# A change to a kernel

A Trainium2 kernel in Tile for eight cores. Each change is traced through the code before it is run; then its result is given, and at the end why.

## The inputs

From the reference program:

~~~python
kernel_name = 'mk_decoder_postln_d1_seqx_r4_0f1b91'
~~~

The reference program's inputs, by name, type and shape, before any split over the cores:

~~~text
x: bfloat16 [16, 256, 512]
ctx_2048: bfloat16 [16, 256, 512]
L0_attn_Wq: bfloat16 [512, 2048]
L0_attn_bq: bfloat16 [2048]
L0_attn_Wk: bfloat16 [512, 512]
L0_attn_bk: bfloat16 [512]
L0_attn_Wv: bfloat16 [512, 512]
L0_attn_bv: bfloat16 [512]
L0_attn_Wo: bfloat16 [2048, 512]
L0_attn_bo: bfloat16 [512]
L0_xattn_w: bfloat16 [512]
L0_xattn_u: bfloat16 [512]
L0_ffn_W: bfloat16 [512, 512]
L0_ffn_bias: bfloat16 [512]
L0_ffn_rw1: bfloat16 [64, 512]
L0_ffn_rb1: bfloat16 [64]
L0_ffn_rw2: bfloat16 [32, 64]
L0_ffn_rb2: bfloat16 [32]
L0_ffn_A: bfloat16 [16, 16, 512]
L0_ffn_B: bfloat16 [16, 512, 16]
L0_ffn_gates: bfloat16 [16]
~~~

## The kernel

This version passes the check below.

~~~python
import numpy as np
import ml_dtypes
import concourse.bass as bass
from concourse import mybir
from concourse.kernels.custom_comms.mesh import tile_mesh_allgather_device
BF = mybir.dt.bfloat16
F = mybir.dt.float32
U32 = mybir.dt.uint32
A = mybir.ActivationFunctionType
OP = mybir.AluOpType
RG = [list(range(8))]
SH = ("core_a", "core_b", "hbm")
H, HKV, D, G = 16, 4, 128, 4
SCALE = 0.25
EPS = 1e-5
SAFE = 2.0 ** 60
def input_shard_spec():
    return {"x": (SH, None, None), "ctx_2048": (SH, None, None)}
def _consts():
    d = np.arange(128)
    eye = np.eye(128)
    theta = 1.0 / 10000.0 ** (np.arange(0, 128, 2, dtype=np.float64) / 128)
    ang = np.arange(256)[None, :] * np.repeat(theta, 2)[:, None]
    sgn = np.where(d % 2 == 0, -1.0, 1.0)[:, None]
    e0 = np.zeros((128, 128))
    e0[0, :] = 1.0
    iota = np.broadcast_to(np.repeat(np.arange(16), 16)[None, :], (128, 256))
    return np.concatenate([eye, e0, np.cos(ang), sgn * np.sin(ang), iota],
                          axis=1).astype(ml_dtypes.bfloat16)
def kernel(tc, ins, outs):
    nc = tc.nc
    V, S, T, P, SY = nc.vector, nc.scalar, nc.tensor, nc.gpsimd, nc.sync
    with tc.sbuf_pool(name="cst", bufs=1) as cs, tc.sbuf_pool(name="wk", bufs=2) as wk, \
            tc.sbuf_pool(name="act", bufs=3) as ac, \
            tc.psum_pool(name="mm", bufs=3) as pm, tc.psum_pool(name="po", bufs=2) as po, \
            tc.psum_pool(name="tp", bufs=2) as tpp, tc.psum_pool(name="ch", bufs=1) as pch:
        S.preload_act_table_set("natural_log_exp_and_others")
        warm = cs.tile([128, 512], BF, name="warm")
        V.memset(warm[:], 0.0)
        csa = cs.tile([128, 256], BF, name="csa")
        csb = cs.tile([128, 768], BF, name="csb")
        tabs = nc.inline_tensor(_consts(), name="tables")
        SY.dma_start(out=csa[:], in_=tabs[:, 0:256])
        xT = cs.tile([128, 4, 512], BF, name="xT")
        wk_s = cs.tile([128, 4, 512], BF, tag="sA", name="wk_s")
        wk_d = ins["L0_attn_Wk"][:].rearrange("(n p) c -> p n c", p=128)
        SY.dma_start(out=wk_s[:, :, 0:256], in_=wk_d[:, :, 0:256])
        SY.dma_start_transpose(out=xT[:, :, 0:256], in_=ins["x"][0])
        SY.dma_start(out=wk_s[:, :, 256:512], in_=wk_d[:, :, 256:512])
        SY.dma_start_transpose(out=xT[:, :, 256:512], in_=ins["x"][1])
        vec = cs.tile([32, 128], BF, name="vec")
        P.memset(vec[:], 0.0)
        P.dma_start(out=vec[16:20, :], in_=ins["L0_attn_bk"][:].rearrange("(h d) -> h d", d=128))
        P.dma_start(out=vec[0:16, :], in_=ins["L0_attn_bq"][:].rearrange("(h d) -> h d", d=128))
        P.dma_start(out=vec[20:24, :], in_=ins["L0_xattn_w"][:].rearrange("(h d) -> h d", d=128))
        P.dma_start(out=vec[24:28, :], in_=ins["L0_xattn_u"][:].rearrange("(h d) -> h d", d=128))
        P.dma_start(out=vec[28:29, 0:64], in_=ins["L0_ffn_rb1"][:].unsqueeze(0))
        wv_s = cs.tile([128, 4, 512], BF, tag="sB", name="wv_s")
        SY.dma_start(out=wv_s[:], in_=ins["L0_attn_Wv"][:].rearrange("(n p) c -> p n c", p=128))
        SY.dma_start(out=csb[:], in_=tabs[:, 256:1024])
        bvr = cs.tile([128, 512], BF, name="bvr")
        P.dma_start(out=bvr[:], in_=ins["L0_attn_bv"][:].unsqueeze(0).to_broadcast([128, 512]))
        bor = cs.tile([128, 512], BF, name="bor")
        P.dma_start(out=bor[:], in_=ins["L0_attn_bo"][:].unsqueeze(0).to_broadcast([128, 512]))
        rowb = cs.tile([128, 512], BF, name="rowb")
        V.memset(rowb[:], 0.0)
        P.dma_start(out=rowb[0:1, :], in_=ins["L0_ffn_bias"][:].unsqueeze(0))
        rw2 = cs.tile([32, 64], BF, name="rw2")
        P.dma_start(out=rw2[:], in_=ins["L0_ffn_rw2"][:])
        rg = cs.tile([128, 2, 16], BF, name="rg")
        P.dma_start(out=rg[64:65, 0, :], in_=ins["L0_ffn_rb2"][0:16].unsqueeze(0))
        P.dma_start(out=rg[64:65, 1, :], in_=ins["L0_ffn_gates"][:].unsqueeze(0))
        wq_s = cs.tile([128, 4, 4, 512], BF, tag="bA", name="wq_s")
        for g in range(4):
            SY.dma_start(out=wq_s[:, g], in_=ins["L0_attn_Wq"][:, g * 512:(g + 1) * 512].rearrange("(n p) c -> p n c", p=128))
        wo_s = cs.tile([128, 16, 512], BF, tag="bB", name="wo_s")
        xn = cs.tile([128, 4, 512], BF, name="xn")
        vT = cs.tile([128, 4, 512], BF, name="vT")
        wT = cs.tile([128, 4, 512], BF, name="wT")
        aT = cs.tile([128, 4, 256], BF, name="aT")
        r1T = cs.tile([128, 4, 64], BF, name="r1T")
        bsb = cs.tile([128, 16, 4, 16], BF, name="bsb")
        def wo_load(q):
            SY.dma_start(out=wo_s[:, q * 4:(q + 1) * 4, :], in_=ins["L0_attn_Wo"][q * 512:(q + 1) * 512, :].rearrange("(n p) c -> p n c", p=128))
        def late_loads(k):
            if k == -1:
                SY.dma_start(out=xn[:], in_=ins["x"][:].flatten_outer_dims().rearrange("(n p) c -> p n c", p=128))
            elif k in (2, 3):
                wo_load(k * 2 - 4)
                wo_load(k * 2 - 3)
            elif k == 4:
                SY.dma_start_transpose(out=vT[:], in_=ins["ctx_2048"][:].flatten_outer_dims())
            elif k == 5:
                SY.dma_start_transpose(out=wT[:], in_=ins["L0_ffn_W"][:])
            elif k == 6:
                SY.dma_start_transpose(out=r1T[:], in_=ins["L0_ffn_rw1"][:])
                SY.dma_start_transpose(out=aT[:], in_=ins["L0_ffn_A"][:].flatten_outer_dims())
            elif k == 7:
                SY.dma_start(out=bsb[:], in_=ins["L0_ffn_B"][:].rearrange("e (p j) r -> p e j r", j=4))
        def ix(t, i):
            if isinstance(i, int):
                return t[:, i]
            v = t[:, bass.ds(i, 1)]
            names = " ".join("abcd"[:len(v.shape) - 2])
            return v.rearrange(f"p o {names} -> p (o {names.split()[0]}) {' '.join(names.split()[1:])}")
        eye, e0 = (csa[:, i * 128:(i + 1) * 128] for i in range(2))
        cosb, sgnb = (csb[:, 256 * i:256 * (i + 1)] for i in range(2))
        iota = csb[:, 512:768]
        def rep(tab, n):
            return tab.unsqueeze(1).to_broadcast([128, n, 256])
        def mm(shape=(128, 512), dt=F):
            return pm.tile(list(shape), dt, tag="mm", name="mm")
        def ch(shape=(128, 512), dt=F):
            return pch.tile(list(shape), dt, tag="ch", name="ch")
        wp = mm()
        for i in range(10):
            T.matmul(wp[:], lhsT=warm[:, 0:128], rhs=warm[:], start=(i == 0), stop=(i == 9))
        epst = cs.tile([128, 1], F, name="epst")
        V.memset(epst[:], EPS)
        vp = tpp.tile([128, 32], BF, tag="tp", name="vp")
        T.transpose(vp[:], vec[:], eye[0:32, 0:32])
        vc = cs.tile([128, 32], F, name="vc")
        V.tensor_copy(out=vc[:], in_=vp[:])
        cn = cs.tile([128, 4], F, name="cn")
        V.tensor_tensor(out=cn[:], in0=vc[:, 20:24], in1=vc[:, 24:28], op=OP.add)
        V.tensor_scalar(out=cn[:], in0=cn[:], scalar1=-1.0, scalar2=None, op0=OP.mult)
        kr = cs.tile([128, 4, 512], BF, name="kr")
        def swapped(dst, src):
            SY.dma_start(out=dst[0:128:2], in_=src[1:128:2])
            return SY.dma_start(out=dst[1:128:2], in_=src[0:128:2]).ins
        def rope(out, src, sw):
            V.tensor_tensor(out=out, in0=src[:], in1=rep(cosb, 4), op=OP.mult)
            V.tensor_tensor(out=sw[:], in0=sw[:], in1=rep(sgnb, 4), op=OP.mult)
            return V.tensor_tensor(out=out, in0=out, in1=sw[:], op=OP.add).ins
        def proj(b, lhs, bias):
            qb = ac.tile([128, 4, 256], BF, tag="qb", name="qb")
            qw = ac.tile([128, 4, 256], BF, tag="qw", name="qw")
            for jp in range(2):
                p = mm((128, 2, 256))
                for jj in range(2):
                    j = jp * 2 + jj
                    for c in range(4):
                        T.matmul(p[:, jj, :], lhsT=lhs(c, j), rhs=xT[:, c, b * 256:(b + 1) * 256], start=(c == 0), stop=(c == 3))
                    S.activation(out=qb[:, j, :], in_=p[:, jj, :], func=A.Identity, bias=vc[:, bias + j:bias + j + 1])
            return qb, qw, swapped(qw, qb)
        def kproj(b):
            kb, kw, last = proj(b, lambda c, j: wk_s[:, c, j * 128:(j + 1) * 128], 16)
            rope(kr[:, :, b * 256:(b + 1) * 256], kb, kw)
            return last
        va = cs.tile([128, 4, 4, 130], BF, name="va")
        P.memset(va[:, :, :, 128:130], 1.0)
        def vproj(tt):
            p = mm()
            for c in range(4):
                T.matmul(p[:], lhsT=xT[:, c, tt * 128:(tt + 1) * 128], rhs=wv_s[:, c, :], start=(c == 0), stop=(c == 3))
            V.tensor_tensor(out=va[:, tt, :, 0:128], in0=p[:].rearrange("p (j d) -> p j d", j=4),
                            in1=bvr[:].rearrange("p (j d) -> p j d", j=4), op=OP.add)
        bp = cs.tile([128, 2, 128, 4], BF, name="bp")
        r2 = cs.tile([128, 16], BF, name="r2")
        hs = [cs.tile([128, 128], BF, name=f"hs{k}") for k in range(2)]
        def prep_ffn():
            for hf in range(2):
                tp = tpp.tile([128, 4, 128], BF, tag="tp", name="tpB")
                for o4 in range(4):
                    src = wk.tile([128, 128], BF, tag="bsrc", name="bsrc")
                    P.tensor_copy(out=src[:].rearrange("p (e r) -> p e r", r=16), in_=bsb[:, hf * 8:(hf + 1) * 8, o4, :])
                    T.transpose(tp[:, o4, :], src[:], eye)
                S.activation(out=bp[:, hf].rearrange("p a j -> p j a"), in_=tp[:], func=A.Copy)
            tp = tpp.tile([64, 32], BF, tag="tp", name="tpR")
            T.transpose(tp[:], rw2[:], eye[0:32, 0:32])
            P.memset(r2[64:128, :], 0.0)
            V.tensor_copy(out=r2[0:64, :], in_=tp[:, 0:16])
            V.tensor_tensor(out=r2[64:65, :], in0=rg[64:65, 0, :], in1=rg[64:65, 1, :], op=OP.add)
            for k in range(2):
                P.memset(hs[k][64:128, :], 0.0)
                P.memset(hs[k][64:65, :], 1.0)
        qr = cs.tile([128, 8, 4, 256], BF, name="qr")
        mark = {}
        def qproj(b, g):
            qb, qw, last = proj(b, lambda c, j: wq_s[:, g, c, j * 128:(j + 1) * 128], g * 4)
            with tc.issue_after(last):
                late_loads(b * 4 + g)
            mark[b, g] = rope(qr[:, b * 4 + g], qb, qw)
        on = cs.tile([128, 4, 16, 128], BF, name="on")
        rl = cs.tile([128, 2, 4, 2, 4], F, name="rl")
        oTs = {}
        def attn(b, g):
            P0 = ac.tile([128, 4, 256], BF, tag="P0", name="P0", bufs=2)
            P1 = ac.tile([128, 4, 128], BF, tag="P1", name="P1", bufs=2)
            q = qr[:, b * 4 + g]
            s0 = b * 256
            for jp in range(2):
                p = mm((128, 2, 256))
                for jj in range(2):
                    T.matmul(p[:, jj], lhsT=kr[:, jp * 2 + jj, s0:s0 + 128], rhs=q[:, jp * 2 + jj, :], start=True, stop=True)
                S.activation(out=P0[:, jp * 2:jp * 2 + 2, :], in_=p[:], func=A.Exp, scale=SCALE)
            P.affine_select(out=P0[:, :, 0:128], in_=P0[:, :, 0:128], pattern=[[0, 4], [1, 128]], compare_op=OP.is_ge, fill=0.0, base=0, channel_multiplier=-1)
            p = mm((128, 4, 128))
            for j in range(4):
                T.matmul(p[:, j], lhsT=kr[:, j, s0 + 128:s0 + 256], rhs=q[:, j, 128:256], start=True, stop=True)
            S.activation(out=P1[:], in_=p[:], func=A.Exp, scale=SCALE)
            P.affine_select(out=P1[:], in_=P1[:], pattern=[[0, 4], [1, 128]], compare_op=OP.is_ge, fill=0.0, base=0, channel_multiplier=-1)
            for th in range(2):
                if g == 0:
                    oTs[b * 2 + th] = ac.tile([128, 16, 128], BF, tag="oT", name="oT")
                for jp in range(2):
                    o = po.tile([128, 2, 256], F, tag="o", name="o")
                    for jj in range(2):
                        j = jp * 2 + jj
                        T.matmul(o[:, jj, 0:129], lhsT=P0[:, j, th * 128:(th + 1) * 128], rhs=va[:, b * 2, j, 0:129], start=True, stop=(th == 0))
                        if th == 1:
                            T.matmul(o[:, jj, 0:129], lhsT=P1[:, j, :], rhs=va[:, b * 2 + 1, j, 0:129], start=False, stop=True)
                    r = rl[:, b, g, th, jp * 2:jp * 2 + 2]
                    V.reciprocal(r, o[:, :, 128])
                    V.tensor_tensor(out=on[:, b * 2 + th, g * 4 + jp * 2:g * 4 + jp * 2 + 2, :], in0=o[:, :, 0:128],
                                    in1=r.unsqueeze(2).to_broadcast([128, 2, 128]), op=OP.mult)
                SY.dma_start_transpose(out=oTs[b * 2 + th][:, g * 4:g * 4 + 4, :],
                                       in_=on[:, b * 2 + th, g * 4:g * 4 + 4, :].rearrange("p h d -> p (h d)"))
        def slow_attn(b, g):
            q = ix(qr, b * 4 + g)
            for th in range(2):
                ns = th + 1
                ss = ac.tile([128, 4, 256], F, tag="ss", name="ss", bufs=1)
                for st in range(ns):
                    p = ch((128, 4, 128))
                    for j in range(4):
                        T.matmul(p[:, j], lhsT=q[:, j, th * 128:(th + 1) * 128], rhs=kr[:, j, bass.ds(b * 256 + st * 128, 128)],
                                 start=True, stop=True)
                    S.activation(out=ss[:, :, st * 128:(st + 1) * 128], in_=p[:], func=A.Copy, scale=SCALE)
                diag = ss[:, :, th * 128:(th + 1) * 128]
                P.affine_select(out=diag, in_=diag, pattern=[[0, 4], [-1, 128]], compare_op=OP.is_ge, fill=-1e30, base=0, channel_multiplier=1)
                mx = ac.tile([128, 4], F, tag="mx", name="mx", bufs=1)
                V.tensor_reduce(out=mx[:], in_=ss[:, :, 0:ns * 128], axis=mybir.AxisListType.X, op=OP.max)
                V.tensor_tensor(out=ss[:, :, 0:ns * 128], in0=ss[:, :, 0:ns * 128],
                                in1=mx[:].unsqueeze(2).to_broadcast([128, 4, ns * 128]), op=OP.subtract)
                pn = ac.tile([128, 4, 256], BF, tag="P0", name="pn", bufs=2)
                S.activation(out=pn[:, :, 0:ns * 128], in_=ss[:, :, 0:ns * 128], func=A.Exp)
                pt = ac.tile([128, 2, 4, 128], BF, tag="qb", name="pt")
                for st in range(ns):
                    tp = tpp.tile([128, 4, 128], BF, tag="tp", name="tps")
                    for j in range(4):
                        T.transpose(tp[:, j, :], pn[:, j, st * 128:(st + 1) * 128], eye)
                    V.tensor_copy(out=pt[:, st], in_=tp[:])
                for jp in range(2):
                    o = po.tile([128, 2, 256], F, tag="o", name="os")
                    for jj in range(2):
                        j = jp * 2 + jj
                        for st in range(ns):
                            T.matmul(o[:, jj, 0:129], lhsT=pt[:, st, j, :], rhs=ix(va, b * 2 + st)[:, j, 0:129],
                                     start=(st == 0), stop=(st == ns - 1))
                    r = ac.tile([128, 2], F, tag="rs", name="rs", bufs=1)
                    V.reciprocal(r[:], o[:, :, 128])
                    V.tensor_tensor(out=on[:, bass.ds(b * 2 + th, 1), bass.ds(g * 4 + jp * 2, 2), :].rearrange("p o j d -> p (o j) d"),
                                    in0=o[:, :, 0:128], in1=r[:].unsqueeze(2).to_broadcast([128, 2, 128]), op=OP.mult)
        def softmax_flag():
            flat = rl[:].rearrange("p a b c d -> p (a b c d)")
            ex = wk.tile([128, 2], F, tag="ex", name="ex")
            V.tensor_reduce(out=ex[:, 0:1], in_=flat, axis=mybir.AxisListType.X, op=OP.max)
            V.tensor_reduce(out=ex[:, 1:2], in_=flat, axis=mybir.AxisListType.X, op=OP.min)
            bad = wk.tile([128, 2], BF, tag="bad", name="bad")
            V.tensor_scalar(out=bad[:, 0:1], in0=ex[:, 0:1], scalar1=SAFE, scalar2=None, op0=OP.is_gt)
            V.tensor_scalar(out=bad[:, 1:2], in0=ex[:, 1:2], scalar1=1.0 / SAFE, scalar2=None, op0=OP.is_lt)
            bads = wk.tile([128, 8, 2], BF, tag="bads", name="bads")
            tile_mesh_allgather_device(tc, bads[:], bad[:], "R p f -> S p R f", replica_groups=RG)
            return bads
        def flag_value(bads):
            pf = ch((1, 16))
            T.matmul(pf[:], lhsT=va[:, 0, 0, 128:129], rhs=bads[:].rearrange("p r f -> p (r f)"), start=True, stop=True)
            fl = wk.tile([1, 1], F, tag="fl", name="fl")
            V.tensor_reduce(out=fl[:], in_=pf[:], axis=mybir.AxisListType.X, op=OP.add)
            fi = wk.tile([1, 1], mybir.dt.int32, tag="flag", name="flag")
            V.tensor_copy(out=fi[:], in_=fl[:])
            return nc.values_load(fi[0:1, 0:1], min_val=0, max_val=2048)
        def ln(ps, out, fast=False):
            st = wk.tile([128, 6], F, tag="st", name="st")
            mv = wk.tile([128, 2], F, tag="mv", name="mv")
            V.bn_stats(out=st[:], in_=ps)
            V.bn_aggr(out=mv[:], in_=st[:])
            lv = wk.tile([128, 1], F, tag="lv", name="lv")
            S.activation(out=lv[:], in_=mv[:, 1:2], func=A.Ln, bias=epst[:])
            rs = wk.tile([128, 1], F, tag="rs", name="rs")
            S.activation(out=rs[:], in_=lv[:], func=A.Exp, scale=-0.5)
            if fast:
                V.tensor_scalar(out=out, in0=ps, scalar1=mv[:, 0:1], scalar2=rs[:], op0=OP.subtract, op1=OP.mult)
            else:
                nm = wk.tile([128, 1], F, tag="nm", name="nm")
                V.scalar_tensor_tensor(out=nm[:], in0=mv[:, 0:1], scalar=-1.0, in1=rs[:], op0=OP.mult, op1=OP.mult)
                S.activation(out=out, in_=ps, func=A.Identity, scale=rs[:], bias=nm[:])
        x1a = cs.tile([128, 4, 512], BF, tag="sA", name="x1a")
        x1Ta = cs.tile([128, 4, 4, 128], BF, name="x1Ta")
        def attn_mm(tt, wo=None):
            fast = wo is None
            wo = wo_s if fast else wo
            p = mm()
            T.matmul(p[:], lhsT=eye, rhs=ix(xn, tt), start=True, stop=False)
            if fast:
                oT = oTs[tt]
            else:
                oT = ac.tile([128, 16, 128], BF, tag="oT", name="oTs")
                for q in range(2):
                    tp = tpp.tile([128, 8, 128], BF, tag="tp", name="tpo")
                    for i in range(8):
                        T.transpose(tp[:, i, :], ix(on, tt)[:, q * 8 + i, :], eye)
                    S.activation(out=oT[:, q * 8:q * 8 + 8, :], in_=tp[:], func=A.Copy)
            for h in range(16):
                T.matmul(p[:], lhsT=oT[:, h, :], rhs=wo[:, h, :], start=False, stop=(h == 15))
            return p
        def attn_ln(tt, p):
            x1 = ix(x1a, tt)
            ln(p[:], x1, fast=isinstance(tt, int) and tt == 3)
            tp = tpp.tile([128, 4, 128], BF, tag="tp", name="tpx")
            for c in range(4):
                T.transpose(tp[:, c, :], x1[:, c * 128:(c + 1) * 128], eye)
            if isinstance(tt, int) and tt < 2:
                S.activation(out=ix(x1Ta, tt), in_=tp[:], func=A.Copy)
            else:
                V.tensor_copy(out=ix(x1Ta, tt), in_=tp[:])
        def attn_out(tt):
            attn_ln(tt, attn_mm(tt))
        prev = {}
        x2a = cs.tile([128, 4, 512], BF, tag="sB", name="x2a")
        x2 = [x2a[:, tt, :] for tt in range(4)]
        x2T = [cs.tile([128, 4, 128], BF, name=f"x2T_{tt}") for tt in range(4)]
        def wkv(tt):
            b, th = tt // 2, tt % 2
            o_ = wk.tile([128, 4, 129], F, tag="ob", name="ob")
            p_ = wk.tile([128, 4, 129], BF, tag="pb", name="pb")
            q_ = wk.tile([128, 4, 129], BF, tag="qbs", name="qbs")
            a2 = wk.tile([128, 4, 129], F, tag="a2", name="a2")
            e2 = wk.tile([128, 4, 129], BF, tag="e2", name="e2")
            ev = wk.tile([128, 4, 129], BF, tag="ev", name="ev")
            P.memset(a2[:, :, 0:1], 0.0)
            for t_, init, pv in zip((o_, ev, e2), (-1e38, 0.0, 0.0), prev.get(b, (None,) * 3)):
                if th == 0:
                    P.memset(t_[:, :, 0:1], init)
                else:
                    P.tensor_copy(out=t_[:, :, 0:1], in_=pv[:, :, 128:129])
            prev[b] = (o_, p_, q_)
            k = x1Ta[:, tt]
            v = vT[:, :, tt * 128:(tt + 1) * 128]
            dl = wk.tile([128, 4, 128], F, tag="dl", name="dl")
            gg = wk.tile([128, 4, 128], F, tag="gg", name="gg")
            ff = wk.tile([128, 4, 128], BF, tag="ff", name="ff")
            t1 = wk.tile([128, 4, 128], BF, tag="t1", name="t1")
            t2 = wk.tile([128, 4, 128], BF, tag="t2", name="t2")
            lt = wk.tile([128, 4, 128], F, tag="lt", name="lt")
            rc = wk.tile([128, 4, 128], BF, tag="rc", name="rc")
            y = wk.tile([128, 4, 128], BF, tag="y", name="y")
            nh = 2
            VP = P if tt < 2 else V
            w_ = 4 // nh
            for hh in range(nh):
                cc = slice(hh * w_, (hh + 1) * w_)
                for c in range(hh * w_, (hh + 1) * w_):
                    V.tensor_tensor_scan(out=o_[:, c, 1:129], data0=k[:, c, :], data1=vc[:, 20 + c:21 + c].to_broadcast([128, 128]),
                                         initial=o_[:, c, 0:1], op0=OP.max, op1=OP.add)
                VP.tensor_tensor(out=dl[:, cc], in0=k[:, cc], in1=o_[:, cc, 0:128], op=OP.subtract)
                S.activation(out=a2[:, cc, 1:129], in_=dl[:, cc], func=A.Exp, scale=-1.0)
                VP.tensor_scalar(out=gg[:, cc], in0=dl[:, cc], scalar1=0.0, scalar2=None, op0=OP.min)
                S.activation(out=e2[:, cc, 1:129], in_=gg[:, cc], func=A.Exp)
                for c in range(hh * w_, (hh + 1) * w_):
                    S.activation(out=ff[:, c, :], in_=dl[:, c, :], func=A.Exp, scale=-1.0, bias=cn[:, c:c + 1])
            for hh in range(nh):
                cc = slice(hh * w_, (hh + 1) * w_)
                def flat(t_):
                    return t_[:, cc].rearrange("p c t -> p (c t)")
                V.tensor_scalar(out=a2[:, cc, 1:129], in0=a2[:, cc, 1:129], scalar1=1.0, scalar2=None, op0=OP.min)
                V.tensor_tensor_scan(out=flat(q_), data0=flat(a2), data1=flat(e2), initial=0.0, op0=OP.mult, op1=OP.add)
                VP.tensor_scalar(out=ff[:, cc], in0=ff[:, cc], scalar1=1e13, scalar2=None, op0=OP.min)
                V.tensor_tensor(out=t2[:, cc], in0=ff[:, cc], in1=q_[:, cc, 0:128], op=OP.mult)
                S.activation(out=lt[:, cc], in_=t2[:, cc], func=A.Ln, bias=1.0)
                S.activation(out=rc[:, cc], in_=lt[:, cc], func=A.Exp, scale=-1.0)
                P.tensor_tensor(out=ev[:, cc, 1:129], in0=e2[:, cc, 1:129], in1=v[:, cc], op=OP.mult)
                V.tensor_tensor_scan(out=flat(p_), data0=flat(a2), data1=flat(ev), initial=0.0, op0=OP.mult, op1=OP.add)
                V.tensor_tensor(out=t1[:, cc], in0=ff[:, cc], in1=p_[:, cc, 0:128], op=OP.mult)
                P.tensor_tensor(out=t1[:, cc], in0=t1[:, cc], in1=v[:, cc], op=OP.add)
            for hh in range(nh):
                cc = slice(hh * w_, (hh + 1) * w_)
                V.tensor_tensor(out=y[:, cc], in0=t1[:, cc], in1=rc[:, cc], op=OP.mult)
            p = ch() if tt < 2 else mm()
            T.matmul(p[:], lhsT=eye, rhs=x1a[:, tt], start=True, stop=False)
            for c in range(4):
                T.matmul(p[:, c * 128:(c + 1) * 128], lhsT=y[:, c, :], rhs=eye, start=False, stop=(c == 3))
            ln(p[:], x2[tt][:], fast=(tt == 3))
            tp = tpp.tile([128, 4, 128], BF, tag="tp", name="tpy")
            for c in range(4):
                T.transpose(tp[:, c, :], x2[tt][:, c * 128:(c + 1) * 128], eye)
            if tt < 3:
                S.activation(out=x2T[tt][:], in_=tp[:], func=A.Copy)
            else:
                V.tensor_copy(out=x2T[tt][:], in_=tp[:])
        o_dram = outs[0][:].rearrange("(r b) (h q) c -> b h q r c", b=2, h=2)
        evs = [None]
        def ffn(tt):
            xk = x2T[tt]
            mc = ch if tt % 2 == 0 else mm
            ph = mc((64, 128))
            for c in range(4):
                T.matmul(ph[:], lhsT=r1T[:, c, :], rhs=xk[:, c, :], start=(c == 0), stop=(c == 3))
            hb = wk.tile([64, 128], F, tag="hb", name="hb")
            hm = wk.tile([64, 128], F, tag="hm", name="hm")
            V.tensor_scalar(out=hm[:], in0=ph[:], scalar1=vc[0:64, 28:29], scalar2=-40.0, op0=OP.add, op1=OP.max)
            V.tensor_scalar(out=hb[:], in0=ph[:], scalar1=vc[0:64, 28:29], scalar2=None, op0=OP.add)
            S.activation(out=hm[:], in_=hm[:], func=A.Exp, scale=-1.0)
            S.activation(out=hm[:], in_=hm[:], func=A.Ln, bias=1.0)
            S.activation(out=hm[:], in_=hm[:], func=A.Exp, scale=-1.0)
            hv = hs[tt % 2]
            V.tensor_tensor(out=hv[0:64, :], in0=hb[:], in1=hm[:], op=OP.mult)
            pl = mc((128, 16))
            T.matmul(pl[:], lhsT=hv[:], rhs=r2[:], start=True, stop=True)
            m8 = wk.tile([128, 8], F, tag="m8", name="m8")
            i8 = wk.tile([128, 8], U32, tag="i8", name="i8")
            V.max(out=m8[:], in_=pl[:])
            sw = wk.tile([128, 4], F, tag="sw", name="sw")
            S.activation(out=sw[:, 2:3], in_=m8[:, 0:1], func=A.Exp, scale=-1.0, bias=m8[:, 1:2])
            S.activation(out=sw[:, 3:4], in_=sw[:, 2:3], func=A.Ln, bias=1.0)
            S.activation(out=sw[:, 0:1], in_=sw[:, 3:4], func=A.Exp, scale=-1.0)
            V.max_index(out=i8[:], in_max=m8[:], in_values=pl[:])
            fi = wk.tile([128, 2], F, tag="fi", name="fi")
            V.tensor_copy(out=fi[:], in_=i8[:, 0:2])
            V.tensor_tensor(out=sw[:, 1:2], in0=sw[:, 0:1], in1=sw[:, 2:3], op=OP.mult)
            def base():
                pb_ = po.tile([128, 512], F, tag="o", name="pb")
                for c in range(4):
                    T.matmul(pb_[:], lhsT=xk[:, c, :], rhs=wT[:, c, :], start=(c == 0), stop=False)
                T.matmul(pb_[:], lhsT=eye, rhs=x2[tt][:], start=False, stop=False)
                T.matmul(pb_[:], lhsT=e0, rhs=rowb[:], start=False, stop=False)
                return pb_
            pb_ = base()
            pa = mc((128, 2, 128))
            for hf in range(2):
                for c in range(4):
                    T.matmul(pa[:, hf, :], lhsT=aT[:, c, hf * 128:(hf + 1) * 128], rhs=xk[:, c, :], start=(c == 0), stop=(c == 3))
            xa = wk.tile([128, 2, 128], BF, tag="xa", name="xa")
            S.activation(out=xa[:], in_=pa[:], func=A.Copy)
            c0 = wk.tile([128, 256], BF, tag="c0", name="c0")
            c1 = wk.tile([128, 256], BF, tag="c1", name="c1")
            V.tensor_scalar(out=c0[:], in0=iota, scalar1=fi[:, 0:1], scalar2=sw[:, 0:1], op0=OP.is_equal, op1=OP.mult)
            V.tensor_scalar(out=c1[:], in0=iota, scalar1=fi[:, 1:2], scalar2=sw[:, 1:2], op0=OP.is_equal, op1=OP.mult)
            pc = mc((128, 2, 128))
            for hf in range(2):
                T.matmul(pc[:, hf, :], lhsT=c0[:, hf * 128:(hf + 1) * 128], rhs=eye, start=True, stop=False)
                T.matmul(pc[:, hf, :], lhsT=c1[:, hf * 128:(hf + 1) * 128], rhs=eye, start=False, stop=True)
            wx = wk.tile([128, 2, 128], BF, tag="wx", name="wx")
            V.tensor_tensor(out=wx[:], in0=xa[:], in1=pc[:], op=OP.mult)
            for hf in range(2):
                T.matmul(pb_[:], lhsT=wx[:, hf, :], rhs=bp[:, hf].rearrange("p a j -> p (a j)"), start=False, stop=(hf == 1))
            ln(pb_[:], mines[tt][:], fast=(tt == 3))
        mines = [cs.tile([128, 512], BF, name=f"mine{tt}") for tt in range(4)]
        def send(tt, tag):
            mine = mines[tt]
            if tt % 2 == 0:
                evs[0] = cs.tile([128, 2, 8, 512], BF, tag=tag, name=f"every{tt}")
            every = evs[0][:, tt % 2]
            tile_mesh_allgather_device(tc, every, mine[:], "R p f -> S p R f", replica_groups=RG)
            SY.dma_start(out=o_dram[tt // 2, tt % 2], in_=every)
        kproj(0)
        last = kproj(1)
        with tc.issue_after(last):
            late_loads(-1)
        vproj(0)
        vproj(1)
        qproj(0, 0)
        vproj(2)
        vproj(3)
        qproj(0, 1)
        qproj(0, 2)
        for tt in range(4):
            P.tensor_tensor(out=xn[:, tt, :], in0=xn[:, tt, :], in1=bor[:], op=OP.add)
        attn(0, 0)
        qproj(0, 3)
        attn(0, 1)
        qproj(1, 0)
        attn(0, 2)
        qproj(1, 1)
        attn(0, 3)
        qproj(1, 2)
        attn_ln(0, attn_mm(0))
        qproj(1, 3)
        attn_ln(1, attn_mm(1))
        attn(1, 0)
        attn(1, 1)
        wkv(0)
        attn(1, 2)
        with tc.issue_after(mark[1, 3]):
            prep_ffn()
        attn(1, 3)
        bads = softmax_flag()
        attn_ln(2, attn_mm(2))
        wkv(1)
        attn_ln(3, attn_mm(3))
        wkv(2)
        ffn(0)
        send(0, "bA")
        wkv(3)
        ffn(1)
        send(1, "bA")
        ffn(2)
        send(2, "bB")
        ffn(3)
        flag = flag_value(bads)
        send(3, "bB")
        with tc.If(flag > 0):
            w2 = cs.tile([128, 16, 512], BF, tag="bA", name="wo_again")
            SY.dma_start(out=w2[:], in_=ins["L0_attn_Wo"][:].rearrange("(n p) c -> p n c", p=128))
            with tc.For_i(0, 2) as b:
                with tc.For_i(0, 4) as g:
                    slow_attn(b, g)
            with tc.For_i(0, 4) as t:
                attn_ln(t, attn_mm(t, w2))
            for tt in range(4):
                wkv(tt)
                ffn(tt)
                send(tt, "bB")
~~~

## The check

Each version is built for the chip and then run in the instruction-level simulator with its race detector on. The run must end, and the outputs must be finite and agree with the reference within bounds. A version can fail by a data race, a semaphore race, a deadlock, NaN or inf, wrong values, a read of memory that it has not written, or a refusal by the build. The simulator fills memory that was never written with NaN and refuses most reads of bytes that still belong to an earlier tile. Tile gives a tile its slot at its first write; tiles of one tag take their slots in the order in which the code first writes them, while other ready work may be reordered; a deadlock over slots is found when the kernel is built.

## Change 1, to the kernel above

~~~diff
--- before.py
+++ after.py
@@ -3,6 +3,7 @@
 import concourse.bass as bass
 from concourse import mybir
 from concourse.kernels.custom_comms.mesh import tile_mesh_allgather_device
+from concourse.libnrt import PhysicalAddress, get_dma_mask_from_physical, logical_to_physical_core_id
 BF = mybir.dt.bfloat16
 F = mybir.dt.float32
 U32 = mybir.dt.uint32
@@ -16,6 +17,10 @@
 SAFE = 2.0 ** 60
 def input_shard_spec():
     return {"x": (SH, None, None), "ctx_2048": (SH, None, None)}
+def _route(arm, rank):
+    first = arm.logical - arm.logical % 8
+    src, dst = (logical_to_physical_core_id(first + r, arm.node_id_4, trn_type="TRN2") for r in (rank, 0))
+    return PhysicalAddress.from_phys(dst), get_dma_mask_from_physical(src, dst)
 def _consts():
     d = np.arange(128)
     eye = np.eye(128)
@@ -454,6 +459,21 @@
             every = evs[0][:, tt % 2]
             tile_mesh_allgather_device(tc, every, mine[:], "R p f -> S p R f", replica_groups=RG)
             SY.dma_start(out=o_dram[tt // 2, tt % 2], in_=every)
+        def send_all():
+            ev = [cs.tile([128, 2, 8, 512], BF, tag=t, name=f"gathered_{t}") for t in ("bA", "bB")]
+            every = [ev[tt // 2][:, tt % 2] for tt in range(4)]
+            with tc.collective(replica_groups=RG, shared_outs=[e[:] for e in ev], sems=4) as cc:
+                for arm in tc.SwitchCoreId([mybir.EngineType.Pool, mybir.EngineType.SP], n=256):
+                    rank = arm.logical % 8
+                    to, mask = _route(arm, rank)
+                    for tt in range(4):
+                        cc.remote_dma(every[tt][:, rank, :], mines[tt][:], remote_sem=cc.sems[tt],
+                                      pid=to.pnc, routing_id=to.rid, dma_engine_mask=mask)
+                    if rank == 0:
+                        total = sum(_route(arm, r)[1].bit_count() for r in range(8))
+                        for tt in range(4):
+                            cc.wait_inc(cc.sems[tt], total, acquire=[every[tt]])
+                            SY.dma_start(out=o_dram[tt // 2, tt % 2], in_=every[tt])
         kproj(0)
         last = kproj(1)
         with tc.issue_after(last):
@@ -491,15 +511,12 @@
         attn_ln(3, attn_mm(3))
         wkv(2)
         ffn(0)
-        send(0, "bA")
         wkv(3)
         ffn(1)
-        send(1, "bA")
         ffn(2)
-        send(2, "bB")
         ffn(3)
         flag = flag_value(bads)
-        send(3, "bB")
+        send_all()
         with tc.If(flag > 0):
             w2 = cs.tile([128, 16, 512], BF, tag="bA", name="wo_again")
             SY.dma_start(out=w2[:], in_=ins["L0_attn_Wo"][:].rearrange("(n p) c -> p n c", p=128))
~~~

### Trace

1. The hunks, in order.
- Import: three routing helpers.
- `_route(arm, rank)`: takes the 8-core group's first logical id, maps `rank` and 0 to physical ids, and returns rank 0's address and an engine mask.
- `send_all`: two tiles `[128, 2, 8, 512]` BF in tags "bA" and "bB", one collective with `sems=4`, a switch over core ids on Pool and SP, four remote DMAs per core, and waits plus output DMAs under `if rank == 0`.
- Main line: the four `send` calls go and `send_all()` follows `flag_value(bads)`. The `If` body keeps its own `send(tt, "bB")`.

2. Space and slots. A gathered tile holds 2*8*512*2 = 16384 bytes per partition. `wq_s` is 4*4*512*2 = 16384 in "bA", `wo_s` 16*512*2 = 16384 in "bB". The old `every0` and `every2` had the same shape in the same tags, so no slot grows. The order in "bA" is `wq_s`, `gathered_bA`, `wo_again`; in "bB" it is `wo_s`, `gathered_bB`, then the slow path's two `every` tiles. The last fast-path read of `wq_s` is in `qproj(1, 3)` and of `wo_s` in `attn_mm(3)`, both before `send_all()`. No slot cycle appears.

3. Indices of the destinations. `every = [ev[tt // 2][:, tt % 2] for tt in range(4)]`.
- tt=0: `ev[0][:, 0]`, `[128, 8, 512]`.
- tt=1: `ev[0][:, 1]`.
- tt=3: `ev[1][:, 1]`.

The remote destination `every[tt][:, rank, :]` is `[128, 512]`, the shape of `mines[tt]`. Ranks 0, 3 and 7 name columns 0, 3 and 7, so eight senders fill eight disjoint columns of one buffer. Dim 0 has 128 partitions. No overlap.

4. Who writes the sources? `ln(pb_[:], mines[tt][:], fast=(tt == 3))` ends each `ffn(tt)`. All four calls precede `send_all()`, and `mines` is built before the first call of `ffn`. The remote DMA is traced as a reader of those tiles, so the four sources are written under that name.

5. May a peer write rank 0's buffer while its PE still reads `wq_s` or `wo_s`? The tiles are handed over in `shared_outs=[e[:] for e in ev]`. Whether that makes a sender wait for the receiver's slot lies inside `tc.collective`, which is not printed. No race is shown by the lines that are.

6. Semaphore counts. Each tt has its own `cc.sems[tt]`, so four flights do not share one counter. The Trainium skill's DMA page warns that two DMAs in flight on one semaphore let a threshold be met early. Here the eight senders do share `cc.sems[tt]`, but the wait is for the whole `total`, which no proper subset reaches if every engine in a mask adds one. `total = sum(_route(arm, r)[1].bit_count() for r in range(8))` uses the function each sender uses for its mask. With masks of 16 bits it would be 128; with 8 bits, 64. Whether a remote DMA adds exactly one per mask bit is decided in unprinted code. The formula agrees with itself.

7. Is the output read ordered? On rank 0, `cc.wait_inc(cc.sems[tt], total, acquire=[every[tt]])` precedes `SY.dma_start(out=o_dram[tt // 2, tt % 2], in_=every[tt])`. The wait names the tile the DMA reads. At tt=0 it covers columns 0..7, and at tt=3 the same in `ev[1][:, 1]`. Rank 0 sends to itself too, so column 0 is filled. That closes rank 0.

8. Crossbar transposes. The Trainium skill says that remote writes beside a core's transposes can hang the DMA rings. The last transposes feed `oTs`, read by `attn_mm(2)` and `attn_mm(3)`, upstream of `mines[2]` and `mines[3]`. `vT` is consumed by `wkv`, `wT`, `r1T` and `aT` by `ffn`. Each core's transposes are upstream of `mines[3]`. A fast peer might still send `mines[0]` while rank 0 transposes, but that depends on the unprinted ready step and on the ordering Tile keeps between transposes and remote sends. No printed line proves a cycle: all data sends go toward rank 0.

9. Ranks 1 to 7. What writes their outputs? Run the arm for rank 3: `rank = 3`; four remote DMAs into rank 0; `if rank == 0` is false; the arm ends. No `SY.dma_start(out=o_dram...)` is issued. The only other writer of `o_dram` is inside `send`, whose remaining calls stand under `with tc.If(flag > 0)`.

10. Does that branch run? `flag` sums indicators of reciprocals above 2^60 or below 2^-60. Ordinary drawn scores trip neither, and each of the eight cores gathers the same `bads`. So `flag` is 0, and on seven cores `outs[0]` has no writer.

11. Are the eight `outs[0]` one buffer or eight? Before the change every core stored all eight columns r of `"(r b) (h q) c -> b h q r c"`, with no ordering between cores. On one common DRAM tensor those would be unordered writes from eight cores, and the race detector passed them. So each core has its own full copy, and the removed code filled all eight. After the change one is filled and seven keep NaN.

12. Does the check compare all copies or only the first core's? No printed line says so. `input_shard_spec` names only inputs. The stated rule is that the outputs must be finite. Read as written, a copy on rank 3 that was never stored breaks it.

13. The slow path after the change. It rewrites `mines[tt]` and uses "bB" twice; `evs[0]` is set at tt=0 before tt=1 uses it. It builds as before and does not run.

14. Weighing. Rank 0's path is coherent: disjoint columns, one semaphore per tt, the full count before the read. The open points on it are the increment per mask bit and the ready step. The fault that the lines show is the missing store on ranks 1 to 7, certain on every schedule if those copies are compared, and harmless if only the first core's copy is read. The forecast is NaN in the outputs of seven cores, with real doubt over which copies are read.

Verdict before the run: it produces NaN or inf (chance of passing: 45 in 100).

### Result

The version passed the check.

## Why change 1 passed

A near version read memory that it had not written, or went out of bounds:

~~~text
concourse.bass_interp.WorkerFailure: Worker process crashed during simulation: 4 (exit code 1), 5 (exit code 1), 6 (exit code 1), 7 (exit code 1), 8 (exit code 1)
Worker 4 raised RuntimeError: Attempt to read data for sbuf tensor gathered_bA_1679 (id: 255) accessed memory that's potentially conflicting with
- wq_s_149 (line 78, id: 18)
(The other workers' errors are in this exception's `raised`, and on stderr.)
~~~

From that version to this one:

~~~diff
--- before.py
+++ after.py
@@ -464,5 +464,5 @@
             every = [ev[tt // 2][:, tt % 2] for tt in range(4)]
             with tc.collective(replica_groups=RG, shared_outs=[e[:] for e in ev], sems=4) as cc:
-                for arm in tc.SwitchCoreId([mybir.EngineType.Pool], n=512):
+                for arm in tc.SwitchCoreId([mybir.EngineType.Pool, mybir.EngineType.SP], n=256):
                     rank = arm.logical % 8
                     to, mask = _route(arm, rank)
@@ -474,6 +474,5 @@
                         for tt in range(4):
                             cc.wait_inc(cc.sems[tt], total, acquire=[every[tt]])
-            for tt in range(4):
-                SY.dma_start(out=o_dram[tt // 2, tt % 2], in_=every[tt])
+                            SY.dma_start(out=o_dram[tt // 2, tt % 2], in_=every[tt])
         kproj(0)
         last = kproj(1)
~~~

The version holds because only rank 0 reads the gathered tiles. Every push `cc.remote_dma(every[tt][:, rank, :], mines[tt][:], ...)` goes to rank 0, so on ranks 1 to 7 nothing on the fast path fills them.

The store `SY.dma_start(out=o_dram[tt // 2, tt % 2], in_=every[tt])` stands under `if rank == 0`, after `cc.wait_inc(cc.sems[tt], total, acquire=[every[tt]])`. That call executes nothing by default. It makes this core's later reads of `every[tt]` wait for the count, and the store is such a read.

In the near version the same store stood after the arms, on all eight cores. The join pads the announced counts, so a core that received nothing still goes on to its read. The message names that read on worker 4: `gathered_bA_1679` against `wq_s_149`, the earlier tile of tag "bA", whose bytes were never overwritten there. The deciding rule, that most reads of bytes still belonging to an earlier tile are refused, comes from the stated check, and such a refusal shows in the message. Workers 4 to 8 crashed; the errors of the others are not printed, so the same pair is only likely there.

The pass also shows that the check needs no store from ranks 1 to 7. Whether it reads one copy or all cores share `outs[0]` is not shown.

On a chip. No chip run of this version is shown, and a pass in the simulator leaves that open.

The trace in hindsight. Steps 11, 12 and 14 turned the guard into the fault; step 9 is right that the arms of ranks 1 to 7 store nothing. Step 11 concluded "So each core has its own full copy" from a race detector's silence, without knowing whether the detector or the check looks across the cores' `outs[0]`. Step 12 saw that "No printed line says so" and still read the finite-output rule as covering seven copies.

The printed lines offered another reading. The pattern `"(r b) (h q) c -> b h q r c"` covers all eight ranks' rows, so rank 0 alone stores a complete result. `_route` sends only to core 0, a deliberate one-core gather. The useful question, which no step asked, was what a read of `every[tt]` on rank 3 would return; step 9 had the facts to answer it.

Step 7 took `cc.wait_inc` for an executed wait that precedes the DMA. The order comes from `acquire=[every[tt]]`; its conclusion stands. Step 10's claim that the scores trip neither bound was assumed from the inputs, not computed. Step 8's reason that "all data sends go toward rank 0" is false: `softmax_flag` still all-gathers `bads` among all eight cores on the fast path, as it did before the change. The race left open in step 5 was not reported in the run.

To carry over. When an all-gather becomes a gather to one core, check that each read of the gathered tile stands only on the core that receives the pushes. Before forecasting failure from missing stores on the other cores, establish which output copies the check reads.
